# Local pass of the GNN kernel: plain fp32 matmuls on full-precision weights in place of the three-term split product

A Trainium2 kernel in raw Bass, reviewed for correctness before it was run.

## The reference

~~~python
import numpy as np
import jax
import jax.numpy as jnp
def _softmax(x, axis=-1):
    return jax.nn.softmax(x, axis=axis)
def _gelu(x):
    return jax.nn.gelu(x, approximate=True)
def _silu(x):
    return jax.nn.silu(x)
def _sigmoid(x):
    return jax.nn.sigmoid(x)
def _layernorm(x, axis=-1, eps=1e-05):
    m = jnp.mean(x, axis=axis, keepdims=True)
    v = jnp.var(x, axis=axis, keepdims=True)
    return (x - m) / jnp.sqrt(v + eps)
def _scatter_add(tgt, idx, src, axis=0):
    return tgt.at[idx].add(src)
def _segment_sum(src, seg, n):
    return jax.ops.segment_sum(src, seg, n)
kernel_name = 'mk_gnn_resnorm_d2_gnn_r64_321876'
def setup_inputs(seed: int=0):
    np.random.seed(seed)
    _w = jnp.asarray
    def _rec_inputs():
        import jax
        import jax.numpy as jnp
        _gk = jax.random.key(seed)
        x = -0.000202 + 1 * jax.random.normal(jax.random.fold_in(_gk, 1), (50000, 128), jnp.float32)
        src = jax.random.randint(jax.random.fold_in(_gk, 2), (25000,), 0, 50000, jnp.int32)
        dst = jnp.minimum((50000 * jax.random.uniform(jax.random.fold_in(_gk, 3), (25000,)) ** 2.0).astype(jnp.int32), 49999)
        _o = jnp.argsort(dst, stable=True)
        src = src[_o]
        dst = dst[_o]
        edge_attr_32 = 0.000196303 + 1.00016 * jax.random.normal(jax.random.fold_in(_gk, 11), (25000, 32), jnp.float32)
        return (x, src, dst, edge_attr_32)
    x, src, dst, edge_attr_32 = _rec_inputs()
    def _L0_gnn_setup():
        import jax, jax.numpy as jnp
        import numpy as np
        N_NODES = 50000
        N_EDGES = 12500
        NINP = 128
        D2 = 2 * NINP
        EPS = 1e-12
        def _l2norm(x):
            n = jnp.sqrt(jnp.sum(x * x, axis=-1, keepdims=True))
            return x / jnp.maximum(n, EPS)
        def _gcn_conv(x, W, b, src, dst, dinv):
            h = x @ W
            norm = dinv[src] * dinv[dst]
            agg = jax.ops.segment_sum(h[src] * norm[:, None], dst, num_segments=x.shape[0])
            agg = agg + (dinv * dinv)[:, None] * h
            return agg + b
        key = jax.random.key(seed)
        ks = jax.random.split(key, 11)
        s1 = 1.0 / np.sqrt(NINP)
        s2 = 1.0 / np.sqrt(D2)
        return {'node_embedding': jax.random.normal(ks[0], (N_NODES, NINP), jnp.float32), 'edge_index': jax.random.randint(ks[1], (2, N_EDGES), 0, N_NODES, dtype=jnp.int64), 'W1': jax.random.normal(ks[2], (NINP, D2), jnp.float32) * s1, 'b1': jnp.zeros((D2,), jnp.float32), 'Wf1': jax.random.normal(ks[3], (D2, D2), jnp.float32) * s2, 'bf1': jnp.zeros((D2,), jnp.float32), 'Wf2': jax.random.normal(ks[4], (D2, D2), jnp.float32) * s2, 'bf2': jnp.zeros((D2,), jnp.float32), 'W2': jax.random.normal(ks[5], (D2, NINP), jnp.float32) * s2, 'b2': jnp.zeros((NINP,), jnp.float32)}
    _L0_gnn_all = _L0_gnn_setup()
    _L0_gnn_in = {k: v for k, v in _L0_gnn_all.items() if k in ('W1', 'b1', 'Wf1', 'bf1', 'Wf2', 'bf2', 'W2', 'b2')}
    del _L0_gnn_all
    def _L1_gnn_setup():
        import jax, jax.numpy as jnp
        import numpy as np
        N, E = (50000, 12500)
        D_IN, HID, H, C, E_DIM = (128, 128, 4, 32, 32)
        key = jax.random.key(seed)
        ks = jax.random.split(key, 16)
        def lin(k, fan_in, fan_out):
            return jax.random.normal(k, (fan_in, fan_out), jnp.float32) / np.sqrt(fan_in)
        return {'x': jax.random.normal(ks[0], (N, D_IN), jnp.float32), 'edge_index': jax.random.randint(ks[1], (2, E), 0, N, jnp.int32), 'edge_attr': jax.random.normal(ks[2], (E, E_DIM), jnp.float32), 'Wq': lin(ks[3], D_IN, HID), 'bq': jnp.zeros((HID,), jnp.float32), 'Wk': lin(ks[4], D_IN, HID), 'bk': jnp.zeros((HID,), jnp.float32), 'Wv': lin(ks[5], D_IN, HID), 'bv': jnp.zeros((HID,), jnp.float32), 'We': lin(ks[6], E_DIM, HID), 'Wskip': lin(ks[7], D_IN, HID), 'bskip': jnp.zeros((HID,), jnp.float32), 'W1': lin(ks[8], HID, HID), 'b1': jnp.zeros((HID,), jnp.float32), 'W2': lin(ks[9], HID, HID), 'b2': jnp.zeros((HID,), jnp.float32)}
    _L1_gnn_all = _L1_gnn_setup()
    _L1_gnn_in = {k: v for k, v in _L1_gnn_all.items() if k in ('Wq', 'bq', 'Wk', 'bk', 'Wv', 'bv', 'We', 'Wskip', 'bskip', 'W1', 'b1', 'W2', 'b2')}
    del _L1_gnn_all
    return {'x': x, 'src': src, 'dst': dst, 'edge_attr_32': edge_attr_32, 'L0_gnn_W1': _L0_gnn_in['W1'], 'L0_gnn_b1': _L0_gnn_in['b1'], 'L0_gnn_Wf1': _L0_gnn_in['Wf1'], 'L0_gnn_bf1': _L0_gnn_in['bf1'], 'L0_gnn_Wf2': _L0_gnn_in['Wf2'], 'L0_gnn_bf2': _L0_gnn_in['bf2'], 'L0_gnn_W2': _L0_gnn_in['W2'], 'L0_gnn_b2': _L0_gnn_in['b2'], 'L1_gnn_Wq': _L1_gnn_in['Wq'], 'L1_gnn_bq': _L1_gnn_in['bq'], 'L1_gnn_Wk': _L1_gnn_in['Wk'], 'L1_gnn_bk': _L1_gnn_in['bk'], 'L1_gnn_Wv': _L1_gnn_in['Wv'], 'L1_gnn_bv': _L1_gnn_in['bv'], 'L1_gnn_We': _L1_gnn_in['We'], 'L1_gnn_Wskip': _L1_gnn_in['Wskip'], 'L1_gnn_bskip': _L1_gnn_in['bskip'], 'L1_gnn_W1': _L1_gnn_in['W1'], 'L1_gnn_b1': _L1_gnn_in['b1'], 'L1_gnn_W2': _L1_gnn_in['W2'], 'L1_gnn_b2': _L1_gnn_in['b2']}
def reference(x, src, dst, edge_attr_32, L0_gnn_W1, L0_gnn_b1, L0_gnn_Wf1, L0_gnn_bf1, L0_gnn_Wf2, L0_gnn_bf2, L0_gnn_W2, L0_gnn_b2, L1_gnn_Wq, L1_gnn_bq, L1_gnn_Wk, L1_gnn_bk, L1_gnn_Wv, L1_gnn_bv, L1_gnn_We, L1_gnn_Wskip, L1_gnn_bskip, L1_gnn_W1, L1_gnn_b1, L1_gnn_W2, L1_gnn_b2):
    import jax
    import jax.numpy as jnp
    def _L0_gnn_ref(node_embedding, edge_index, W1, b1, Wf1, bf1, Wf2, bf2, W2, b2):
        import jax, jax.numpy as jnp
        import numpy as np
        N_NODES = 50000
        N_EDGES = 12500
        NINP = 128
        D2 = 2 * NINP
        EPS = 1e-12
        def _l2norm(x):
            n = jnp.sqrt(jnp.sum(x * x, axis=-1, keepdims=True))
            return x / jnp.maximum(n, EPS)
        def _gcn_conv(x, W, b, src, dst, dinv):
            h = x @ W
            norm = dinv[src] * dinv[dst]
            agg = jax.ops.segment_sum(h[src] * norm[:, None], dst, num_segments=x.shape[0])
            agg = agg + (dinv * dinv)[:, None] * h
            return agg + b
        src, dst = (edge_index[0], edge_index[1])
        n = node_embedding.shape[0]
        deg = jax.ops.segment_sum(jnp.ones(src.shape[0], node_embedding.dtype), dst, num_segments=n) + 1.0
        dinv = jax.lax.rsqrt(deg)
        x = _gcn_conv(node_embedding, W1, b1, src, dst, dinv)
        x = _l2norm(x)
        def f(z):
            z1 = _gcn_conv(z, Wf1, bf1, src, dst, dinv)
            z1 = _l2norm(z1)
            return _gcn_conv(z1, Wf2, bf2, src, dst, dinv) + z
        k1 = f(x)
        k2 = f(x + 0.5 * k1)
        k3 = f(x + 0.5 * k2)
        k4 = f(x + k3)
        x = x + (k1 + 2.0 * k2 + 2.0 * k3 + k4) / 6.0
        return _gcn_conv(x, W2, b2, src, dst, dinv)
    def _L1_gnn_ref(x, edge_index, edge_attr, Wq, bq, Wk, bk, Wv, bv, We, Wskip, bskip, W1, b1, W2, b2):
        import jax, jax.numpy as jnp
        import numpy as np
        N, E = (50000, 12500)
        D_IN, HID, H, C, E_DIM = (128, 128, 4, 32, 32)
        src, dst = (edge_index[0], edge_index[1])
        n = x.shape[0]
        q = (x @ Wq + bq).reshape(n, H, C)
        k = (x @ Wk + bk).reshape(n, H, C)
        v = (x @ Wv + bv).reshape(n, H, C)
        e = (edge_attr @ We).reshape(-1, H, C)
        kj = k[src] + e
        vj = v[src] + e
        alpha = jnp.einsum('ehc,ehc->eh', q[dst], kj) / np.sqrt(C)
        amax = jax.ops.segment_max(alpha, dst, num_segments=n)
        amax = jnp.where(jnp.isfinite(amax), amax, 0.0)
        ex = jnp.exp(alpha - amax[dst])
        denom = jax.ops.segment_sum(ex, dst, num_segments=n)
        alpha = ex / (denom[dst] + 1e-16)
        agg = jax.ops.segment_sum(vj * alpha[:, :, None], dst, num_segments=n)
        out = agg.reshape(n, HID) + (x @ Wskip + bskip)
        h = jax.nn.gelu(out @ W1 + b1, approximate=True)
        h = jax.nn.gelu(h @ W2 + b2, approximate=True)
        return out + h
    edge_index = jnp.stack([src, dst])
    x = _layernorm(x + _L0_gnn_ref(x, edge_index, L0_gnn_W1, L0_gnn_b1, L0_gnn_Wf1, L0_gnn_bf1, L0_gnn_Wf2, L0_gnn_bf2, L0_gnn_W2, L0_gnn_b2), axis=-1)
    x = _layernorm(x + _L1_gnn_ref(x, edge_index, edge_attr_32, L1_gnn_Wq, L1_gnn_bq, L1_gnn_Wk, L1_gnn_bk, L1_gnn_Wv, L1_gnn_bv, L1_gnn_We, L1_gnn_Wskip, L1_gnn_bskip, L1_gnn_W1, L1_gnn_b1, L1_gnn_W2, L1_gnn_b2), axis=-1)
    return x
_drawn_inputs = setup_inputs
def setup_inputs(seed=0):
    import zlib
    import numpy as np
    out = dict(_drawn_inputs(seed))
    spreads = {'L0_gnn_b1': (0.0, 0.364),
     'L0_gnn_bf1': (0.0, 0.1),
     'L0_gnn_bf2': (0.0, 0.1),
     'L0_gnn_b2': (0.0, 0.1),
     'L1_gnn_bq': (0.0, 0.731),
     'L1_gnn_bk': (0.0, 0.8),
     'L1_gnn_bv': (0.0, 0.1),
     'L1_gnn_bskip': (0.0, 0.1),
     'L1_gnn_b1': (0.0, 0.308),
     'L1_gnn_b2': (0.0, 0.1)}
    factors = {}
    for name, (base, spread) in spreads.items():
        noise = np.random.default_rng([zlib.crc32(name.encode()), seed]).standard_normal(out[name].shape)
        drawn = base * np.exp(spread * noise) if base else spread * noise
        out[name] = jnp.asarray(drawn.astype(out[name].dtype))
    for name, factor in factors.items():
        out[name] = (out[name] * factor).astype(out[name].dtype)
    return out
~~~

## The kernel before

This version passed the check below.

Parts that the change does not touch are left out, as marked.

~~~python
import concourse.bass as bass
from concourse import mybir
F32 = mybir.dt.float32
F32R = mybir.dt.float32r
BF16 = mybir.dt.bfloat16
I32 = mybir.dt.int32
ALU = mybir.AluOpType
ACT = mybir.ActivationFunctionType
AX = mybir.AxisListType
P = 128
NODES, EDGES = 50000, 25000
D, H2 = 128, 256
HEADS, HC, ED = 4, 32, 32
TE = -(-EDGES // P)
TL = -(-(-(-NODES // P) - TE) // 8) * 8
TN = TE + TL
SLOTS, NPAD = TE * P, TN * P
FILL = NPAD
XW = D + 2
NONE = 1 << 28
L2_EPS, LN_EPS, DEN_EPS = 1e-12, 1e-5, 1e-16
NEG = -3.0e38
RK = (0.5, 0.5, 1.0)
# ... lines 24 to 53 left out
class Phase:
# ... lines 55 to 75 left out
    def ring_end(self, name, s):
        return self.base.get(name + str(s), 0) + self.rate[name + "*"] * len(range(s, self.count, self.ring))
def staggered(eng, blocks, size, early, steps):
    def there(b, q):
        return not isinstance(b, int) or (0 <= b < blocks if early[q] else 0 < b <= blocks)
# ... lines 81 to 100 left out
class StaggerPhase:
    def __init__(self, counts, blocks, early, rates):
        self.base, self.rates, self.blocks, self.early = dict(counts.total), rates, blocks, early
        for name, r in rates.items():
# ... lines 105 to 131 left out
def gnn_kernel(nc, a, out):
    tensors = {}
    def sb(name, shape, dt=F32):
        return nc.alloc_sbuf_tensor(name, list(shape), dt)
    def dram(name, shape, dt=F32):
        return nc.dram_tensor(name, list(shape), dt, kind="Internal").ap()
    class Sems(dict):
        def __missing__(self, name):
            self[name] = nc.alloc_semaphore(name)
            return self[name]
    S = Sems()
# ... lines 143 to 160 left out
    src_row1 = sb("src_row1", [P, TE], I32)
    src_row = sb("src_row", [P, TE], I32)
    dst_row = sb("dst_row", [P, TE], I32)
    dinv = sb("dinv", [P, TE])
    node_of = sb("node_of", [P, TN], I32)
    src_i = sb("src_i", [P, TE], I32)
    dst_i = sb("dst_i", [P, TE], I32)
    zero_i = sb("zero_i", [P, TE], I32)
    free_i = sb("free_i", [P, TE], I32)
    slot_id_i = sb("slot_id_i", [P, TE], I32)
    node_pos = sb("node_pos", [P, TN], I32)
    for name, ks, width in (("w1", 1, H2), ("wf1", 2, H2), ("wf2", 2, H2), ("w2", 2, D)):
        tensors[name + "_hi"] = sb(name + "_hi", [P, ks, width], F32R)
        tensors[name + "_lo"] = sb(name + "_lo", [P, ks, width], F32R)
    for name, width in (("b1", H2), ("bf1", H2), ("bf2", H2), ("b2", D)) + tuple((f"bf2_{r}", H2) for r in range(4)):
        tensors[name] = sb(name, [P, width])
    ones_r = sb("ones_r", [P, P], F32R)
    bf2_parts = sb("bf2_parts", [P, H2], F32R)
    psum = [nc.alloc_psum_tensor(f"bank{i}", [P, 512], F32) for i in range(8)]
    m = dict(locals(), **tensors)
    prepare(nc, a, S, counts, m)
    local_pass(nc, a, S, counts, m)
    if a.get("stop") == "local":
        return m
    coupled_stages(nc, a, S, counts, m)
# ... lines 186 to 189 left out
def prepare(nc, a, S, counts, m):
# ... lines 191 to 193 left out
    def sb(name, shape, dt=F32):
        return ctx.enter_context(nc.sbuf_tensor(name, list(shape), dt))
    with ctx:
# ... lines 197 to 235 left out
        NV = [0]
        with nc.Block() as block:
# ... lines 238 to 262 left out
            def _(pool):
# ... lines 264 to 267 left out
                nc.gpsimd.iota(cols[:], [[1, TN]], base=0, channel_multiplier=0,
                               allow_small_or_imprecise_dtypes=True).then_inc(S["masks"], 1)
                nc.gpsimd.iota(part[:], [[0, 1]], base=0, channel_multiplier=1,
                               allow_small_or_imprecise_dtypes=True).then_inc(S["masks"], 1)
                nc.gpsimd.iota(node_f[:], [[P, TN]], base=0, channel_multiplier=1,
                               allow_small_or_imprecise_dtypes=True).then_inc(S["masks"], 1)
                pool.wait_ge(S["filled"], 2)
                nc.gpsimd.affine_select(ident[:], ident[:], [[-1, P]], ALU.not_equal, 1.0, base=0,
# ... lines 276 to 341 left out
        with nc.Block() as block:
            @block.vector
            def _(dve):
# ... lines 345 to 355 left out
                v.tensor_copy(tmp[:], tmp[:]).then_inc(S["alone"], 1)
                def prefix(vec, width, name, total_psum, within_psum, res):
                    dve.wait_ge(S[name], 1)
                    link(v.memset(tmp2[:], 0.0))
# ... lines 360 to 455 left out
def edge_tables(nc, S, counts, m, pool):
# ... lines 457 to 460 left out
    def gather(index, table, result, bound, prefill=None):
        pg = counts.phase(turns, {"index_set": 1, "gathered*": 64, "kept": 1}, ring=2)
        def ask(j, s):
# ... lines 464 to 469 left out
            for i in range(4):
                pool.indirect_dma_start(
                    out=got[:, s, i:i + 1], out_offset=None, in_=table,
                    in_offset=bass.IndirectOffsetOnAxis(ap=stage_a[:, s, i:i + 1], axis=0),
                    bounds_check=bound, oob_is_err=False).then_inc(S[f"gathered{s}"], 16)
        def keep(j, s):
            pool_wait(pool, S[f"gathered{s}"], pg.ring_at("gathered", j, s), S["apart"])
# ... lines 477 to 482 left out
    def put(j, s):
# ... lines 484 to 488 left out
        for i in range(4):
            pool.indirect_dma_start(
                out=m["free_tab"], in_=stage_b[:, s, i:i + 1], in_offset=None,
                out_offset=bass.IndirectOffsetOnAxis(ap=stage_a[:, s, i:i + 1], axis=0),
                bounds_check=SLOTS - 1, oob_is_err=False).then_inc(S[f"scattered{s}"], 16)
    skewed(pool, turns, [(0, put)], ring=2)
    for s in range(2):
        pool.wait_ge(S[f"scattered{s}"], pf.ring_end("scattered", s))
    rank_f, far_f = m["rank_f"], m["far_f"]
    def link(ins, n):
        ins.then_inc(S["pool_linked"], 1)
        pool.wait_ge(S["pool_linked"], n)
    link(g.tensor_copy(rank_f[:], m["src_row1"][:]), 1)
    link(g.tensor_scalar(far_f[:], rank_f[:], float(FILL), float(NONE), ALU.is_lt, ALU.mult), 2)
    link(g.tensor_scalar(rank_f[:], rank_f[:], float(-FILL), 0.0, ALU.add, ALU.max), 3)
    link(g.tensor_tensor(rank_f[:], rank_f[:], far_f[:], ALU.add), 4)
    link(g.tensor_copy(free_i[:], rank_f[:]), 5)
    gather(free_i, m["free_tab"], m["src_row"], SLOTS - 1, prefill=m["src_row1"])
def split_weights(nc, a, S, m):
    parts = [("w1", 1, H2, "L0_gnn_W1"), ("wf1", 2, H2, "L0_gnn_Wf1"), ("wf2", 2, H2, "L0_gnn_Wf2"),
             ("w2", 2, D, "L0_gnn_W2")]
    with nc.sbuf_tensor("w_in", [P, 4, 2, H2], F32) as w_in, nc.sbuf_tensor("b_rest", [P, H2], F32) as b_rest:
        with nc.Block() as block:
            @block.sync
            def _(sp):
                for n, (name, ks, width, key) in enumerate(parts):
                    sp.dma_start(w_in[:, n, 0:ks, 0:width], a[key].rearrange("(k p) n -> p k n", p=P)
                                 ).then_inc(S["weights_in"], 16)
                for name, key, width in (("b1", "L0_gnn_b1", H2), ("bf1", "L0_gnn_bf1", H2),
                                         ("bf2", "L0_gnn_bf2", H2), ("b2", "L0_gnn_b2", D)):
                    sp.dma_start(m[name][:], a[key].partition_broadcast(P)).then_inc(S["biases_in"], 16)
                sp.wait_ge(S["biases_in"], 64)
            @block.scalar
            def _(act):
                act.wait_ge(S["weights_in"], 64)
                for n, (name, ks, width, _) in enumerate(parts):
                    last = nc.scalar.activation(m[name + "_hi"][:, 0:ks, :], w_in[:, n, 0:ks, 0:width], ACT.Copy)
                last.then_inc(S["w_hi"], 1)
                act.wait_ge(S["biases_in"], 64)
                nc.scalar.activation(m["bf2_parts"][:], m["bf2"][:], ACT.Copy).then_inc(S["b_hi"], 1)
            @block.vector
            def _(dve):
                dve.wait_ge(S["weights_in"], 64)
                dve.wait_ge(S["w_hi"], 1)
                dve.wait_ge(S["biases_in"], 64)
                for r, s in enumerate((0.5, 0.5, 1.0, 1 / 6)):
                    nc.vector.tensor_scalar(m[f"bf2_{r}"][:], m["bf2"][:], s, None, ALU.mult)
                for n, (name, ks, width, _) in enumerate(parts):
                    nc.vector.tensor_tensor(m[name + "_lo"][:, 0:ks, :], w_in[:, n, 0:ks, 0:width],
                                            m[name + "_hi"][:, 0:ks, :].bitcast(F32), ALU.subtract)
                nc.vector.tensor_scalar(m["ones_r"][:], m["ident"][:], 0.0, 1.0, ALU.mult, ALU.add)
                dve.wait_ge(S["b_hi"], 1)
                nc.vector.tensor_tensor(b_rest[:], m["bf2"][:], m["bf2_parts"][:].bitcast(F32), ALU.subtract
                                        ).then_inc(S["b_split"], 1)
                dve.wait_ge(S["b_split"], 1)
                nc.vector.tensor_scalar(b_rest[:], b_rest[:], m["ident"][:, 1:2], None, ALU.mult
                                        ).then_inc(S["b_split"], 1)
                dve.wait_ge(S["b_split"], 2)
                nc.vector.scalar_tensor_tensor(m["bf2_parts"][:], m["bf2_parts"][:].bitcast(F32), m["ident"][:, 0:1],
                                               b_rest[:], ALU.mult, ALU.add)
def product(nc, out, hi, lo, w_hi, w_lo, ks, bias=None):
    n, last = 0, None
    for x, w in ((hi, w_hi), (hi, w_lo), (lo, w_hi)):
        for k in range(ks):
            last = nc.tensor.matmul(out, x(k), w[:, k, :], start=(n == 0), stop=(n == 3 * ks - 1 and not bias))
            n += 1
    if bias:
        last = nc.tensor.matmul(out, bias[0][:], bias[1][:], start=False, stop=True)
    return last
def local_pass(nc, a, S, counts, m):
    from contextlib import ExitStack
    ctx = ExitStack()
    def sb(name, shape, dt=F32):
        return ctx.enter_context(nc.sbuf_tensor(name, list(shape), dt))
    G, C = 4, 10
    R = 2 * G
    Q = G * C
    blocks = TL // (2 * G)
    kind = ["first"] + ["mid", "end"] * 4 + ["last"]
# ... lines 568 to 573 left out
    with ctx:
        m["stage_a"] = sb("stage_a", [P, 2, 4], I32)
        m["stage_b"] = sb("stage_b", [P, 2, 4], I32)
        m["got"] = sb("got", [P, 2, 4], I32)
        m["rank_f"] = sb("rank_f", [P, TE])
        m["far_f"] = sb("far_f", [P, TE])
        x_in = sb("lx_in", [P, R, 2, XW])
        x_add = sb("lx_add", [P, R, 2, D])
        z = [sb(f"lz{i}", [P, R, 2, H2]) for i in range(4)]
        t = sb("lt", [P, R, 2, H2])
        xf = sb("lxf", [P, R, 2, H2])
        x1 = sb("lx1", [P, R, 2, D])
        rest = sb("lrest", [P, R, 2, H2])
        x_hi = sb("lx_hi", [P, 4, 2, H2], F32R)
        x_lo = sb("lx_lo", [P, 4, 2, H2], F32R)
        squares = sb("lsquares", [P, 4, 2, H2])
        ss = sb("lss", [P, R, 2])
        root = sb("lroot", [P, R, 2])
        inv = sb("linv", [P, R, 2])
        inv2 = sb("linv2", [P, R, 2])
        stats = sb("lstats", [P, R, 2, 6])
        mv = sb("lmv", [P, R, 2, 2])
        source = {0: None, 9: xf}
        target, table = {0: z[0], 9: x1}, {0: m["z_tab"][0], 9: m["x1_tab"]}
        for r in range(4):
            source[2 * r + 1], target[2 * r + 1], table[2 * r + 1] = z[r], t, m["t_tab"][r]
            source[2 * r + 2] = t
            target[2 * r + 2] = z[r + 1] if r < 3 else xf
            table[2 * r + 2] = m["z_tab"][r + 1] if r < 3 else m["xf_tab"]
        def out_name(h, too):
            return f"stored_too{h}" if too else f"stored{h}"
        def store_class(c):
            return 1 if kind[c] == "mid" else 0
        normed = [1 if kind[layer[q]] in ("first", "mid") else 0 for q in range(Q)]
        rooted = [1 if kind[layer[q]] != "end" else 0 for q in range(Q)]
        one = [1] * Q
        rates = {
            "turned": one, "high": one, "low": one, "product": one, "taken": one,
            "rest_set": [[0, 0, 0, 0, 1, 0, 1, 0, 3, 1][layer[q]] for q in range(Q)],
            "rest_begun": [1 if layer[q] in (2, 8) else 0 for q in range(Q)],
            "chain": [2 if kind[layer[q]] == "last" else 0 for q in range(Q)],
            "squared": normed, "clamped": rooted, "rooted": rooted, "inverted": [5 * x for x in rooted],
            "done_act": normed, "done": [1 if kind[layer[q]] == "last" else 0 for q in range(Q)],
        }
        ph = StaggerPhase(counts, blocks, early, rates)
        turns_of = [len(range(odd, blocks, 2)) for odd in range(2)]
        base = dict(counts.total)
        for odd in range(2):
            for g in range(G):
                h = odd * G + g
# ... lines 624 to 640 left out
        def done(b, q):
            name = {"end": "taken", "last": "done"}.get(kind[layer[q]], "done_act")
            return S[name], ph.at(name, b, q)
        def bank(b, q):
            return (q // 2 if isinstance(b, int) and b in (0, blocks) else q) % 4
        def tiles(b, q):
            return bass.ds((block_of(b, q) * G + group[q]) * 2 + TE, 2)
        with nc.Block() as block:
# ... lines 649 to 652 left out
            def _(sp):
                def load(b, q, odd):
# ... lines 655 to 658 left out
                    if before:
                        sp.wait_ge(S["taken"], ph.at("taken", *before))
                    sp.dma_start(x_in[:, h, :, :], m["x_tab"].rearrange("(t p) c -> p t c", p=P)[:, tiles(b, q), :]
                                 ).then_inc(S[f"own_in{h}"], 16)
# ... lines 663 to 680 left out
                        sp.wait_ge(S[f"stored{h}"], counts.total[f"stored{h}"])
                        sp.wait_ge(S[f"stored_too{h}"], counts.total[f"stored_too{h}"])
            @block.tensor
            def _(pe):
                def turn(b, q, odd):
                    c, h = layer[q], odd * G + group[q]
                    if c == 0:
                        pe.wait_ge(S[f"own_in{h}"], landed(f"own_in{h}", block_of(b, q), odd, 1, 1))
                    else:
                        pe.wait_ge(*done(*slot(b, q, c - 1)))
                    prev = ph.back(b, q, 4)
                    if prev:
                        pe.wait_ge(S["low"], ph.at("low", *prev))
                    src = x_in if c == 0 else source[c]
                    for k in range(1 if c == 0 else 2):
                        for i in range(2):
                            last = nc.tensor.transpose(psum[bank(b, q)][:, k * H2 + i * P:k * H2 + (i + 1) * P],
                                                       src[:, h, i, k * P:(k + 1) * P], ident[:])
                    last.then_inc(S["turned"], 1)
                def multiply(b, q, odd):
                    c, n = layer[q], bank(b, q)
                    pe.wait_ge(S["high"], ph.at("high", b, q))
                    pe.wait_ge(S["low"], ph.at("low", b, q))
                    prev = ph.back(b, q, 4)
                    if prev:
                        pe.wait_ge(S["taken"], ph.at("taken", *prev))
                    w, ks, width = {"first": ("w1", 1, H2), "mid": ("wf1", 2, H2), "end": ("wf2", 2, H2),
                                    "last": ("w2", 2, D)}[kind[c]]
                    for i in range(2):
                        last = product(nc, psum[4 + n][:, i * width:(i + 1) * width],
                                       lambda k: x_hi[:, n, k, i * P:(i + 1) * P],
                                       lambda k: x_lo[:, n, k, i * P:(i + 1) * P],
                                       m[w + "_hi"], m[w + "_lo"], ks,
                                       (m["ones_r"], m["bf2_parts"]) if kind[c] == "end" else None)
                    last.then_inc(S["product"], 1)
                staggered(pe, blocks, Q, early, [(0, turn), (2, multiply)])
            @block.scalar
            def _(act):
                def high(b, q, odd):
                    n = H2 if layer[q] == 0 else 2 * H2
                    k = bank(b, q)
                    act.wait_ge(S["turned"], ph.at("turned", b, q))
                    prev = ph.back(b, q, 4)
                    if prev:
                        act.wait_ge(S["product"], ph.at("product", *prev))
                    nc.scalar.activation(x_hi[:, k].rearrange("p k n -> p (k n)")[:, 0:n], psum[k][:, 0:n],
                                         ACT.Copy).then_inc(S["high"], 1)
                def begin_rest(b, q, odd):
                    c, h = layer[q], odd * G + group[q]
                    if c not in (2, 8):
                        return
                    act.wait_ge(S["done_act"], ph.at("done_act", *slot(b, q, 0)))
                    if c == 8:
                        act.wait_ge(S["taken"], ph.at("taken", *slot(b, q, 6)))
                    else:
                        before = slot_two_back(b, q, 9)
                        if before:
                            act.wait_ge(S["taken"], ph.at("taken", *before))
                    nc.scalar.activation(rest[:, h, :, :], z[0][:, h, :, :], ACT.Copy, scale=1.5 if c == 2 else -1 / 3
                                         ).then_inc(S["rest_begun"], 1)
                def scale(b, q, odd):
                    if not normed[q]:
                        return
# ... lines 744 to 748 left out
                    last.then_inc(S["done_act"], 1)
                def square(b, q, odd):
                    if not normed[q]:
                        return
                    c, h = layer[q], odd * G + group[q]
                    act.wait_ge(S["taken"], ph.at("taken", b, q))
                    for i in range(2):
                        last = nc.scalar.activation(squares[:, bank(b, q), i, :], target[c][:, h, i, :], ACT.Square,
                                                    accum_out=ss[:, h, i:i + 1])
                    last.then_inc(S["squared"], 1)
                def take_root(b, q, odd):
                    if not rooted[q]:
                        return
                    h = odd * G + group[q]
                    act.wait_ge(S["clamped"], ph.at("clamped", b, q))
                    nc.scalar.activation(root[:, h, :], ss[:, h, :], ACT.Sqrt).then_inc(S["rooted"], 1)
                staggered(act, blocks, Q, early, [(0, high), (6, scale), (1, begin_rest), (4, square), (5, take_root)])
            @block.vector
            def _(dve):
                def invert(b, q, odd):
                    if not rooted[q]:
                        return
                    c, h = layer[q], odd * G + group[q]
                    dve.wait_ge(S["rooted"], ph.at("rooted", b, q))
                    v.reciprocal(inv[:, h, :], root[:, h, :]).then_inc(S["inverted"], 1)
                    dve.wait_ge(S["inverted"], ph.at("inverted", b, q, 1))
                    v.tensor_tensor(inv2[:, h, :], inv[:, h, :], inv[:, h, :], ALU.mult).then_inc(S["inverted"], 1)
                    dve.wait_ge(S["inverted"], ph.at("inverted", b, q, 2))
                    v.tensor_tensor(inv2[:, h, :], inv2[:, h, :], ss[:, h, :], ALU.mult).then_inc(S["inverted"], 1)
                    dve.wait_ge(S["inverted"], ph.at("inverted", b, q, 3))
                    v.tensor_scalar(inv2[:, h, :], inv2[:, h, :], -0.5, 1.5, ALU.mult, ALU.add
                                    ).then_inc(S["inverted"], 1)
                    dve.wait_ge(S["inverted"], ph.at("inverted", b, q, 4))
                    v.tensor_tensor(inv[:, h, :], inv[:, h, :], inv2[:, h, :], ALU.mult).then_inc(S["inverted"], 1)
                    if kind[c] == "last":
                        dve.wait_ge(S["inverted"], ph.at("inverted", b, q))
                        for i in range(2):
                            last = v.tensor_scalar(x1[:, h, i, :], x1[:, h, i, :], mv[:, h, i, 0:1], inv[:, h, i:i + 1],
                                                   ALU.subtract, ALU.mult)
                        last.then_inc(S["done"], 1)
                def low(b, q, odd):
                    n = H2 if layer[q] == 0 else 2 * H2
                    k = bank(b, q)
                    dve.wait_ge(S["high"], ph.at("high", b, q))
                    v.tensor_tensor(x_lo[:, k].rearrange("p k n -> p (k n)")[:, 0:n], psum[k][:, 0:n],
                                    x_hi[:, k].rearrange("p k n -> p (k n)")[:, 0:n].bitcast(F32),
                                    ALU.subtract).then_inc(S["low"], 1)
                def bias(name, width):
                    return m[name][:].unsqueeze(1).to_broadcast([P, 2, width])
                def add_rest(b, q, odd):
                    c, h = layer[q], odd * G + group[q]
                    if kind[c] == "end":
                        r = c // 2 - 1
                        if r in (1, 2):
                            v.scalar_tensor_tensor(rest[:, h, :, :], z[r][:, h, :, :], RK[r], z[0][:, h, :, :],
                                                   ALU.mult, ALU.add).then_inc(S["rest_set"], 1)
                        elif r == 3:
                            dve.wait_ge(S["rest_begun"], ph.at("rest_begun", b, q))
                            for n, s in enumerate((1 / 3, 2 / 3, 0.5)):
# ... lines 808 to 811 left out
                    elif kind[c] == "last":
                        dve.wait_ge(S[f"others_in{h}"], landed(f"others_in{h}", block_of(b, q), odd, 1, 1))
                        v.tensor_tensor(rest[:, h, :, 0:D], x_add[:, h, :, :], bias("b2", D), ALU.add
                                        ).then_inc(S["rest_set"], 1)
                def take(b, q, odd):
                    c, h, n = layer[q], odd * G + group[q], bank(b, q)
                    y = psum[4 + n][:, 0:2 * H2].rearrange("p (i n) -> p i n", i=2)
# ... lines 819 to 826 left out
                    if kind[c] == "end":
# ... lines 828 to 830 left out
                        else:
                            dve.wait_ge(S["rest_set"], ph.at("rest_set", b, q))
                        dve.wait_ge(S["product"], ph.at("product", b, q))
                        v.scalar_tensor_tensor(out, y, b_scale, rest[:, h, :, :], ALU.mult, ALU.add
                                               ).then_inc(S["taken"], 1)
                    elif kind[c] == "last":
                        dve.wait_ge(S["rest_set"], ph.at("rest_set", b, q))
                        dve.wait_ge(S["product"], ph.at("product", b, q))
                        v.tensor_tensor(out, psum[4 + n][:, 0:2 * D].rearrange("p (i n) -> p i n", i=2),
                                        rest[:, h, :, 0:D], ALU.add).then_inc(S["taken"], 1)
                        dve.wait_ge(S["taken"], ph.at("taken", b, q))
                        for i in range(2):
                            last = v.bn_stats(stats[:, h, i, :], out[:, i, :])
# ... lines 844 to 848 left out
                    else:
                        if c == 0:
                            v.tensor_copy(m["node_of"][:, tiles(b, q)], x_in[:, h, :, D])
                        dve.wait_ge(S["product"], ph.at("product", b, q))
                        v.tensor_tensor(out, y, bias({"first": "b1", "mid": "bf1"}[kind[c]], H2), ALU.add
                                        ).then_inc(S["taken"], 1)
                def clamp(b, q, odd):
                    h = odd * G + group[q]
                    if kind[layer[q]] == "last":
                        dve.wait_ge(S["chain"], ph.at("chain", b, q))
                        v.tensor_scalar(ss[:, h, :], mv[:, h, :, 1], LN_EPS, None, ALU.add
                                        ).then_inc(S["clamped"], 1)
                    elif normed[q]:
                        dve.wait_ge(S["squared"], ph.at("squared", b, q))
                        v.tensor_scalar(ss[:, h, :], ss[:, h, :], L2_EPS ** 2, None, ALU.max
                                        ).then_inc(S["clamped"], 1)
                staggered(dve, blocks, Q, early, [(6, invert), (5, clamp), (1, low), (3, add_rest), (3, take)])
def coupled_stages(nc, a, S, counts, m):
    from contextlib import ExitStack
    ctx = ExitStack()
    def sb(name, shape, dt=F32):
        t = ctx.enter_context(nc.sbuf_tensor(name, list(shape), dt))
        m[name] = t
        return t
    with ctx:
        sb("c_own", [P, 4, 2, H2])
        sb("c_rows", [P, 4, 2, H2])
        sb("c_sums", [P, 4, 2, P])
        for i in range(4):
# ... lines 878 to 897 left out
def coupled_stage(nc, S, counts, m, kind, r, source, target, others):
# ... lines 899 to 923 left out
    def past(j, n):
        return not isinstance(j, int) or j >= n
    def tiles(table, j, width):
        return table.rearrange("(t p) c -> p t c", p=P)[:, bass.ds(j * 2, 2), 0:width]
    def row_width(t):
        return t[:, :, :, 0:XW] if first else t
    with nc.Block() as block:
        @block.sync
        def _(sp):
# ... lines 933 to 943 left out
            def load_others(j, s):
                if past(j, 4):
                    sp.wait_ge(S["taken"], ph.at("taken", j - 4))
                for n, table in enumerate(others):
                    width = D if final else H2
# ... lines 949 to 963 left out
        def _(pool):
            def gather(j, s):
# ... lines 966 to 977 left out
                if first:
                    for i in range(2):
# ... lines 980 to 983 left out
                        ).then_inc(S[f"{own_in}{s}"], 16)
            def invert(j, s):
                if final:
                    pool_wait(pool, S["chain"], ph.at("chain", j), S["apart"])
# ... lines 988 to 1009 left out
        def _(pe):
            def add_up(i):
                def step(j, s):
# ... lines 1013 to 1017 left out
                    nc.tensor.matmul(psum[s % 2][:, i * win:(i + 1) * win], sums[:, s, i, :], rows[:, s, i, 0:win],
                                     start=True, stop=True).then_inc(S["summed"], 1)
                return step
            def turn(j, s):
                pe.wait_ge(S["u_set"], ph.at("u_set", j))
                if past(j, 2):
                    pe.wait_ge(S["low"], ph.at("low", j - 2))
                for k in range(ks):
                    for i in range(2):
                        last = nc.tensor.transpose(psum[2 + s % 2][:, k * H2 + i * P:k * H2 + (i + 1) * P],
                                                   u[:, s % 2, i, k * P:(k + 1) * P], ident[:])
                last.then_inc(S["turned"], 1)
            def multiply(j, s):
                pe.wait_ge(S["low"], ph.at("low", j))
                if past(j, 2):
                    pe.wait_ge(S["taken"], ph.at("taken", j - 2))
                for i in range(2):
                    last = product(nc, psum[4 + s % 2][:, i * wout:(i + 1) * wout],
                                   lambda k: x_hi[:, s % 2, k, i * P:(i + 1) * P],
                                   lambda k: x_lo[:, s % 2, k, i * P:(i + 1) * P], m[w + "_hi"], m[w + "_lo"], ks)
                last.then_inc(S["product"], 1)
            skewed(pe, pairs, [(0, add_up(0)), (2, turn), (0, add_up(1)), (3, multiply)])
        @block.scalar
        def _(act):
            n = ks * H2
            def high(j, s):
                act.wait_ge(S["turned"], ph.at("turned", j))
                if past(j, 2):
                    act.wait_ge(S["product"], ph.at("product", j - 2))
                nc.scalar.activation(x_hi[:, s % 2].rearrange("p k n -> p (k n)")[:, 0:n], psum[2 + s % 2][:, 0:n],
                                     ACT.Copy).then_inc(S["high"], 1)
            def scale(j, s):
                act.wait_ge(S["inverted"], ph.at("inverted", j))
                for i in range(2):
                    last = nc.scalar.activation(y[:, s, i, :], y[:, s, i, :], ACT.Copy, scale=inv[:, s, i:i + 1])
                last.then_inc(S["done"], 1)
            def square(j, s):
                act.wait_ge(S["taken"], ph.at("taken", j))
                if past(j, 1):
                    act.wait_ge(S["squared"], ph.at("squared", j - 1))
# ... lines 1058 to 1074 left out
        def _(dve):
# ... lines 1076 to 1104 left out
            def add_own(j, s):
                dve.wait_ge(S["summed"], ph.at("summed", j))
                dve.wait_ge(S[f"{own_in}{s}"], ph.ring_at(own_in, j, s))
                if past(j, 2):
                    dve.wait_ge(S["turned"], ph.at("turned", j - 2))
                if first:
                    v.tensor_copy(dinv[:, bass.ds(j * 2, 2)], own[:, s, :, D + 1])
# ... lines 1112 to 1122 left out
                last.then_inc(S["u_set"], 1)
            def low(j, s):
                n = ks * H2
                dve.wait_ge(S["high"], ph.at("high", j))
                v.tensor_tensor(x_lo[:, s % 2].rearrange("p k n -> p (k n)")[:, 0:n], psum[2 + s % 2][:, 0:n],
                                x_hi[:, s % 2].rearrange("p k n -> p (k n)")[:, 0:n].bitcast(F32),
                                ALU.subtract).then_inc(S["low"], 1)
            def add_rest(j, s):
                dve.wait_ge(S[f"others_in{s}"], ph.ring_at("others_in", j, s))
                count = [0]
# ... lines 1133 to 1148 left out
                if end:
# ... lines 1150 to 1153 left out
                    last.then_inc(S["rest_set"], 1)
            def take(j, s):
                bank, pr = psum[4 + s % 2], rest[:, s % 2, :, :]
                if past(j, 4):
                    dve.wait_ge(S[f"stored{s}"], ph.ring_at("stored", j, s, back=1))
                if normed:
                    dve.wait_ge(S["product"], ph.at("product", j))
                    for i in range(2):
                        last = v.scalar_tensor_tensor(y[:, s, i, :], bank[:, i * H2:(i + 1) * H2],
                                                      dinv[:, bass.ds(j * 2 + i, 1)], m[{"first": "b1", "mid": "bf1"}[kind]][:],
                                                      ALU.mult, ALU.add)
                    last.then_inc(S["taken"], 1)
                    return
                dve.wait_ge(S["rest_set"], ph.at("rest_set", j))
                dve.wait_ge(S["product"], ph.at("product", j))
                by = scale_ if end else dinv
                for i in range(2):
                    last = v.scalar_tensor_tensor(y[:, s, i, 0:wout], bank[:, i * wout:(i + 1) * wout],
                                                  by[:, bass.ds(j * 2 + i, 1)], pr[:, i, 0:wout], ALU.mult, ALU.add)
                last.then_inc(S["taken"], 1)
                if final:
                    dve.wait_ge(S["taken"], ph.at("taken", j))
                    for i in range(2):
                        last = v.bn_stats(m["stats"][:, s, i, :], y[:, s, i, 0:D])
# ... lines 1178 to 1194 left out
def attention(nc, a, S, counts, m):
    from contextlib import ExitStack
    ctx = ExitStack()
    def sb(name, shape, dt=F32):
        t = ctx.enter_context(nc.sbuf_tensor(name, list(shape), dt))
        m[name] = t
        return t
    with ctx:
# ... lines 1203 to 1213 left out
        with nc.sbuf_tensor("run_max", [P, SLOTS // 32], F32) as run_max:
# ... lines 1215 to 1218 left out
def scores(nc, a, S, counts, m):
    from contextlib import ExitStack
    ctx = ExitStack()
    def sb(name, shape, dt=F32):
        return ctx.enter_context(nc.sbuf_tensor(name, list(shape), dt))
# ... lines 1224 to 1230 left out
    with ctx:
# ... lines 1232 to 1239 left out
        with nc.Block() as block:
            @block.sync
            def _(sp):
                for n, key in enumerate(("Wk", "Wv", "Wq")):
                    sp.dma_start(m["w_kvq"][:, n * D:(n + 1) * D], a["L1_gnn_" + key]).then_inc(S["a_weights"], 16)
                for n in range(2):
                    sp.dma_start(m["w_edge"][0:ED, n * D:(n + 1) * D], a["L1_gnn_We"]).then_inc(S["a_weights"], 16)
# ... lines 1247 to 1249 left out
                for name, key in (("w_skip", "Wskip"), ("w_up", "W1"), ("w_down", "W2")):
                    sp.dma_start(m[name][:], a["L1_gnn_" + key]).then_inc(S["a_weights"], 16)
                for name, key in (("b_skip", "bskip"), ("b_up", "b1"), ("b_down", "b2")):
                    sp.dma_start(m[name][:], a["L1_gnn_" + key].unsqueeze(1)).then_inc(S["a_weights"], 16)
                def load(j, s):
                    if past(j, 4):
# ... lines 1256 to 1367 left out
def run_maxima(nc, a, S, m, run_max):
    from contextlib import ExitStack
    ctx = ExitStack()
    def sb(name, shape, dt=F32):
        return ctx.enter_context(nc.sbuf_tensor(name, list(shape), dt))
# ... lines 1373 to 1450 left out
def weighted_sums(nc, S, counts, m):
    from contextlib import ExitStack
    ctx = ExitStack()
    def sb(name, shape, dt=F32):
        return ctx.enter_context(nc.sbuf_tensor(name, list(shape), dt))
# ... lines 1456 to 1585 left out
def finish(nc, S, counts, m, pairs, tile0, coupled):
    from contextlib import ExitStack
    ctx = ExitStack()
    def sb(name, shape, dt=F32):
        return ctx.enter_context(nc.sbuf_tensor(name, list(shape), dt))
# ... lines 1591 to 1746 left out
def kernel(**inputs):
# ... lines 1748 to 1771 left out
    a = {n[3:]: nc.dram_tensor(n, v.shape, mybir.dt.from_np(v.dtype), kind="ExternalInput").ap()
         for n, v in arrays.items()}
    out = nc.dram_tensor("out_dram", [NODES, D], F32, kind="ExternalOutput").ap()
# ... lines 1775 to 1778 left out
~~~

## The change

The local pass stops splitting each transposed activation into a rounded part and a remainder. ScalarE now copies the transposed tile once into an fp32 buffer `xt`, and TensorE multiplies it by the unsplit weights, kept resident as `w1_w`, `wf1_w`, `wf2_w` and `w2_w`. This removes the `low` step from VectorE and replaces the `high` and `low` semaphores by one `copied` semaphore. The coupled stages keep the split weights, and one shared load fills both forms.

~~~diff
--- before.py
+++ after.py
@@ -169,8 +169,9 @@
     free_i = sb("free_i", [P, TE], I32)
     slot_id_i = sb("slot_id_i", [P, TE], I32)
     node_pos = sb("node_pos", [P, TN], I32)
     for name, ks, width in (("w1", 1, H2), ("wf1", 2, H2), ("wf2", 2, H2), ("w2", 2, D)):
+        tensors[name + "_w"] = sb(name + "_w", [P, ks, width])
         tensors[name + "_hi"] = sb(name + "_hi", [P, ks, width], F32R)
         tensors[name + "_lo"] = sb(name + "_lo", [P, ks, width], F32R)
     for name, width in (("b1", H2), ("bf1", H2), ("bf2", H2), ("b2", D)) + tuple((f"bf2_{r}", H2) for r in range(4)):
         tensors[name] = sb(name, [P, width])
@@ -506,14 +507,14 @@
     gather(free_i, m["free_tab"], m["src_row"], SLOTS - 1, prefill=m["src_row1"])
 def split_weights(nc, a, S, m):
     parts = [("w1", 1, H2, "L0_gnn_W1"), ("wf1", 2, H2, "L0_gnn_Wf1"), ("wf2", 2, H2, "L0_gnn_Wf2"),
              ("w2", 2, D, "L0_gnn_W2")]
-    with nc.sbuf_tensor("w_in", [P, 4, 2, H2], F32) as w_in, nc.sbuf_tensor("b_rest", [P, H2], F32) as b_rest:
+    with nc.sbuf_tensor("b_rest", [P, H2], F32) as b_rest:
         with nc.Block() as block:
             @block.sync
             def _(sp):
                 for n, (name, ks, width, key) in enumerate(parts):
-                    sp.dma_start(w_in[:, n, 0:ks, 0:width], a[key].rearrange("(k p) n -> p k n", p=P)
+                    sp.dma_start(m[name + "_w"][:], a[key].rearrange("(k p) n -> p k n", p=P)
                                  ).then_inc(S["weights_in"], 16)
                 for name, key, width in (("b1", "L0_gnn_b1", H2), ("bf1", "L0_gnn_bf1", H2),
                                          ("bf2", "L0_gnn_bf2", H2), ("b2", "L0_gnn_b2", D)):
                     sp.dma_start(m[name][:], a[key].partition_broadcast(P)).then_inc(S["biases_in"], 16)
@@ -521,9 +522,9 @@
             @block.scalar
             def _(act):
                 act.wait_ge(S["weights_in"], 64)
                 for n, (name, ks, width, _) in enumerate(parts):
-                    last = nc.scalar.activation(m[name + "_hi"][:, 0:ks, :], w_in[:, n, 0:ks, 0:width], ACT.Copy)
+                    last = nc.scalar.activation(m[name + "_hi"][:, 0:ks, :], m[name + "_w"][:], ACT.Copy)
                 last.then_inc(S["w_hi"], 1)
                 act.wait_ge(S["biases_in"], 64)
                 nc.scalar.activation(m["bf2_parts"][:], m["bf2"][:], ACT.Copy).then_inc(S["b_hi"], 1)
             @block.vector
@@ -533,9 +534,9 @@
                 dve.wait_ge(S["biases_in"], 64)
                 for r, s in enumerate((0.5, 0.5, 1.0, 1 / 6)):
                     nc.vector.tensor_scalar(m[f"bf2_{r}"][:], m["bf2"][:], s, None, ALU.mult)
                 for n, (name, ks, width, _) in enumerate(parts):
-                    nc.vector.tensor_tensor(m[name + "_lo"][:, 0:ks, :], w_in[:, n, 0:ks, 0:width],
+                    nc.vector.tensor_tensor(m[name + "_lo"][:, 0:ks, :], m[name + "_w"][:],
                                             m[name + "_hi"][:, 0:ks, :].bitcast(F32), ALU.subtract)
                 nc.vector.tensor_scalar(m["ones_r"][:], m["ident"][:], 0.0, 1.0, ALU.mult, ALU.add)
                 dve.wait_ge(S["b_hi"], 1)
                 nc.vector.tensor_tensor(b_rest[:], m["bf2"][:], m["bf2_parts"][:].bitcast(F32), ALU.subtract
@@ -551,8 +552,14 @@
     for x, w in ((hi, w_hi), (hi, w_lo), (lo, w_hi)):
         for k in range(ks):
             last = nc.tensor.matmul(out, x(k), w[:, k, :], start=(n == 0), stop=(n == 3 * ks - 1 and not bias))
             n += 1
+    if bias:
+        last = nc.tensor.matmul(out, bias[0][:], bias[1][:], start=False, stop=True)
+    return last
+def full_product(nc, out, x, w, ks, bias=None):
+    for k in range(ks):
+        last = nc.tensor.matmul(out, x(k), w[:, k, :], start=(k == 0), stop=(k == ks - 1 and not bias))
     if bias:
         last = nc.tensor.matmul(out, bias[0][:], bias[1][:], start=False, stop=True)
     return last
 def local_pass(nc, a, S, counts, m):
@@ -583,10 +590,9 @@
         t = sb("lt", [P, R, 2, H2])
         xf = sb("lxf", [P, R, 2, H2])
         x1 = sb("lx1", [P, R, 2, D])
         rest = sb("lrest", [P, R, 2, H2])
-        x_hi = sb("lx_hi", [P, 4, 2, H2], F32R)
-        x_lo = sb("lx_lo", [P, 4, 2, H2], F32R)
+        xt = sb("lxt", [P, 4, 2, H2])
         squares = sb("lsquares", [P, 4, 2, H2])
         ss = sb("lss", [P, R, 2])
         root = sb("lroot", [P, R, 2])
         inv = sb("linv", [P, R, 2])
@@ -607,9 +613,9 @@
         normed = [1 if kind[layer[q]] in ("first", "mid") else 0 for q in range(Q)]
         rooted = [1 if kind[layer[q]] != "end" else 0 for q in range(Q)]
         one = [1] * Q
         rates = {
-            "turned": one, "high": one, "low": one, "product": one, "taken": one,
+            "turned": one, "copied": one, "product": one, "taken": one,
             "rest_set": [[0, 0, 0, 0, 1, 0, 1, 0, 3, 1][layer[q]] for q in range(Q)],
             "rest_begun": [1 if layer[q] in (2, 8) else 0 for q in range(Q)],
             "chain": [2 if kind[layer[q]] == "last" else 0 for q in range(Q)],
             "squared": normed, "clamped": rooted, "rooted": rooted, "inverted": [5 * x for x in rooted],
@@ -689,43 +695,40 @@
                     else:
                         pe.wait_ge(*done(*slot(b, q, c - 1)))
                     prev = ph.back(b, q, 4)
                     if prev:
-                        pe.wait_ge(S["low"], ph.at("low", *prev))
+                        pe.wait_ge(S["copied"], ph.at("copied", *prev))
                     src = x_in if c == 0 else source[c]
                     for k in range(1 if c == 0 else 2):
                         for i in range(2):
                             last = nc.tensor.transpose(psum[bank(b, q)][:, k * H2 + i * P:k * H2 + (i + 1) * P],
                                                        src[:, h, i, k * P:(k + 1) * P], ident[:])
                     last.then_inc(S["turned"], 1)
                 def multiply(b, q, odd):
                     c, n = layer[q], bank(b, q)
-                    pe.wait_ge(S["high"], ph.at("high", b, q))
-                    pe.wait_ge(S["low"], ph.at("low", b, q))
+                    pe.wait_ge(S["copied"], ph.at("copied", b, q))
                     prev = ph.back(b, q, 4)
                     if prev:
                         pe.wait_ge(S["taken"], ph.at("taken", *prev))
                     w, ks, width = {"first": ("w1", 1, H2), "mid": ("wf1", 2, H2), "end": ("wf2", 2, H2),
                                     "last": ("w2", 2, D)}[kind[c]]
                     for i in range(2):
-                        last = product(nc, psum[4 + n][:, i * width:(i + 1) * width],
-                                       lambda k: x_hi[:, n, k, i * P:(i + 1) * P],
-                                       lambda k: x_lo[:, n, k, i * P:(i + 1) * P],
-                                       m[w + "_hi"], m[w + "_lo"], ks,
+                        last = full_product(nc, psum[4 + n][:, i * width:(i + 1) * width],
+                                       lambda k: xt[:, n, k, i * P:(i + 1) * P], m[w + "_w"], ks,
                                        (m["ones_r"], m["bf2_parts"]) if kind[c] == "end" else None)
                     last.then_inc(S["product"], 1)
                 staggered(pe, blocks, Q, early, [(0, turn), (2, multiply)])
             @block.scalar
             def _(act):
-                def high(b, q, odd):
+                def copy(b, q, odd):
                     n = H2 if layer[q] == 0 else 2 * H2
                     k = bank(b, q)
                     act.wait_ge(S["turned"], ph.at("turned", b, q))
                     prev = ph.back(b, q, 4)
                     if prev:
                         act.wait_ge(S["product"], ph.at("product", *prev))
-                    nc.scalar.activation(x_hi[:, k].rearrange("p k n -> p (k n)")[:, 0:n], psum[k][:, 0:n],
-                                         ACT.Copy).then_inc(S["high"], 1)
+                    nc.scalar.activation(xt[:, k].rearrange("p k n -> p (k n)")[:, 0:n], psum[k][:, 0:n],
+                                         ACT.Copy).then_inc(S["copied"], 1)
                 def begin_rest(b, q, odd):
                     c, h = layer[q], odd * G + group[q]
                     if c not in (2, 8):
                         return
@@ -761,9 +764,9 @@
                         return
                     h = odd * G + group[q]
                     act.wait_ge(S["clamped"], ph.at("clamped", b, q))
                     nc.scalar.activation(root[:, h, :], ss[:, h, :], ACT.Sqrt).then_inc(S["rooted"], 1)
-                staggered(act, blocks, Q, early, [(0, high), (6, scale), (1, begin_rest), (4, square), (5, take_root)])
+                staggered(act, blocks, Q, early, [(0, copy), (6, scale), (1, begin_rest), (4, square), (5, take_root)])
             @block.vector
             def _(dve):
                 def invert(b, q, odd):
                     if not rooted[q]:
@@ -785,15 +788,8 @@
                         for i in range(2):
                             last = v.tensor_scalar(x1[:, h, i, :], x1[:, h, i, :], mv[:, h, i, 0:1], inv[:, h, i:i + 1],
                                                    ALU.subtract, ALU.mult)
                         last.then_inc(S["done"], 1)
-                def low(b, q, odd):
-                    n = H2 if layer[q] == 0 else 2 * H2
-                    k = bank(b, q)
-                    dve.wait_ge(S["high"], ph.at("high", b, q))
-                    v.tensor_tensor(x_lo[:, k].rearrange("p k n -> p (k n)")[:, 0:n], psum[k][:, 0:n],
-                                    x_hi[:, k].rearrange("p k n -> p (k n)")[:, 0:n].bitcast(F32),
-                                    ALU.subtract).then_inc(S["low"], 1)
                 def bias(name, width):
                     return m[name][:].unsqueeze(1).to_broadcast([P, 2, width])
                 def add_rest(b, q, odd):
                     c, h = layer[q], odd * G + group[q]
@@ -861,9 +857,9 @@
                     elif normed[q]:
                         dve.wait_ge(S["squared"], ph.at("squared", b, q))
                         v.tensor_scalar(ss[:, h, :], ss[:, h, :], L2_EPS ** 2, None, ALU.max
                                         ).then_inc(S["clamped"], 1)
-                staggered(dve, blocks, Q, early, [(6, invert), (5, clamp), (1, low), (3, add_rest), (3, take)])
+                staggered(dve, blocks, Q, early, [(6, invert), (5, clamp), (3, add_rest), (3, take)])
 def coupled_stages(nc, a, S, counts, m):
     from contextlib import ExitStack
     ctx = ExitStack()
     def sb(name, shape, dt=F32):
~~~

## The check

The check is the build for the chip, then a run in the instruction-level simulator with its race detector on. The run must end, and the outputs must be finite and agree with the reference within bounds. The ways it can end:

A. it passes
B. a data race: two accesses to the same memory (SBUF, PSUM or DRAM) that nothing orders, a PSUM bank conflict among them
C. a semaphore race: a wait that different increments can meet, or an increment or clear that is not ordered with a wait and can change what the wait sees
D. deadlock or hang: instructions wait on each other for ever, whether the build finds the cycle, the simulator stops, or the run times out
E. NaN or inf turns up in an output or on the way
F. wrong values: finite, but they differ from the reference by more than the check allows
G. a read of memory that was never written or still holds another tile's data, or an access out of bounds
H. the build refuses the kernel: no space, an operand or instruction that the hardware rules do not allow, or a check of the builder such as low-precision accumulation
I. the chip stops the program with an error

## The review, before the run

**`xt`.** ScalarE writes it in `copy` and TensorE reads it in `multiply`. The read waits `ph.at("copied", b, q)`. The rewrite four slots later waits `ph.at("product", *prev)`. Safe.

**PSUM banks 0-3.** The transposes write them and only ScalarE reads them now. `turn` waits `ph.at("copied", *prev)`, so the bank is free. Safe.

**PSUM banks 4-7.** `multiply` still waits `taken` four slots back. Safe.

**Counts.** `copied` has rate `one` and a single `then_inc` per slot on ScalarE. `high` and `low` leave the local rates, so the coupled stages start from a smaller base. Their increments drop by the same amount. Consistent.

**Shapes.** For layer 0, 256 columns fill `xt[:, k]` at k = 0 and `ks` is 1. Other layers use 512 columns and `ks` 2. The weight DMA shapes equal `[P, ks, width]`.

**Space.** The resident weights add 1+2+2+1 = 6 KiB per partition. The local pass drops one 8 KiB buffer, and the 8 KiB `w_in` is gone. Later stages carry 6 KiB more; their sizes are only partly shown.

**Matmul forms.** Plain fp32 operands are already used in `add_up`. The fp32r bias matmul closes the same group with `start=False`. Numerics can only improve.

**Order that the removed step carried.** `low` waited `high`, which waited `turned`, which followed TensorE's wait on `own_in{h}`. VectorE ran `low(q)` two trips before `take(q)`. Every `take` therefore followed the landing of its `x_in` tile without naming that semaphore.

- `squares` and `ss`: `clamp(q-4)` waits `squared` before `take(q)` on VectorE, and `square(q)` waits `taken(q)`. No dependence on `low`.
- `inv`, `t` and `z`: ordered through `done_act` or `taken`, then `turn`, then `product`. No dependence on `low`.
- `x_add`: VectorE waits `others_in{h}` itself.
- `x_in`: in `take` for layer 0, `v.tensor_copy(m["node_of"][:, tiles(b, q)], x_in[:, h, :, D])` stands before `dve.wait_ge(S["product"], ph.at("product", b, q))`. No shown line makes VectorE wait `own_in{h}`.

**Working the `x_in` case.** In steady state an earlier slot covers it. TensorE runs `turn(q)` on trip q and `multiply(q-1)` on trip q+1, so `product(q-1)` follows the `own_in` wait for q. `take(q-1)` waits that product before `take(q)` starts. With only every second slot active, `turn(q)` still precedes `multiply(q-2)` inside trip q.

The first active slot has no predecessor. In block 0, `invert` and `clamp` have nothing to do before the first `take`, and `add_rest` does nothing for kind `first`. No VectorE instruction precedes the staggered steps in this block. VectorE therefore reaches the first `tensor_copy` with no wait on the load.

The SP load into `x_in[:, h]` has only just been issued. A DMA costs about 2 µs, by the Trainium skill's page "DMA: Bandwidth & Descriptors". VectorE's read and the DMA's write of column `D` are unordered. The stale value would also become a node number in `node_of`.

The omitted opening lines of `take` could hold an `own_in` wait. In the old version such a wait was redundant, and those lines more likely hold the store waits for the target buffers.

The bytes probably belonged to tensors of `prepare`, so a race report is likelier than a NaN or a never-written read.

**Least trusted place:** the layer-0 `tensor_copy` out of `x_in` in `take`, at the first slot.

Chances: A 0.15, B 0.67, C 0.01, D 0.02, E 0.03, F 0.02, G 0.04, H 0.05, I 0.01.

Forecast: B

## The result

The version read memory that it had not written, or went out of bounds.

~~~text
RuntimeError: Attempt to read data for sbuf tensor lx_in (id: 85) accessed memory that's potentially conflicting with
  - dst_f (line 196, 
~~~

## The repair

A later version passed the same check. Against the failing version:

~~~diff
--- before.py
+++ after.py
@@ -837,21 +837,21 @@
                         dve.wait_ge(S["taken"], ph.at("taken", b, q))
                         for i in range(2):
                             last = v.bn_stats(stats[:, h, i, :], out[:, i, :])
                         last.then_inc(S["chain"], 1)
                         pool_wait(dve, S["chain"], ph.at("chain", b, q, 1), S["apart"])
                         for i in range(2):
                             last = v.bn_aggr(mv[:, h, i, :], stats[:, h, i, :])
                         last.then_inc(S["chain"], 1)
                     else:
+                        dve.wait_ge(S["product"], ph.at("product", b, q))
                         if c == 0:
                             v.tensor_copy(m["node_of"][:, tiles(b, q)], x_in[:, h, :, D])
-                        dve.wait_ge(S["product"], ph.at("product", b, q))
                         v.tensor_tensor(out, y, bias({"first": "b1", "mid": "bf1"}[kind[c]], H2), ALU.add
                                         ).then_inc(S["taken"], 1)
                 def clamp(b, q, odd):
                     h = odd * G + group[q]
                     if kind[layer[q]] == "last":
                         dve.wait_ge(S["chain"], ph.at("chain", b, q))
                         v.tensor_scalar(ss[:, h, :], mv[:, h, :, 1], LN_EPS, None, ALU.add
                                         ).then_inc(S["clamped"], 1)
                     elif normed[q]:
~~~

## Why

**The fault.** In `take`, layer 0 reads the freshly loaded tile before any wait that covers the load:

`v.tensor_copy(m["node_of"][:, tiles(b, q)], x_in[:, h, :, D])`

The next line is `dve.wait_ge(S["product"], ph.at("product", b, q))`, one instruction too late. The change did not touch either line. It removed the step that had protected the copy.

**What protected it before.** VectorE ran `(1, low)` two steps ahead of `(3, take)` for the same slot. `low` waited `high`. ScalarE raised `high` only after `turned`. TensorE raised `turned` only after `pe.wait_ge(S[f"own_in{h}"], ...)`. So VectorE learned of the load through a semaphore that never named it. With `low` gone, the VectorE list is `(6, invert), (5, clamp), (3, add_rest), (3, take)`.

**Order of events.** For the first active slot of block 0, `invert` and `clamp` have no earlier slot to serve, and `add_rest` does nothing for kind `first`. VectorE then reaches the copy with no wait on `own_in{h}`, and the DMA into `x_in[:, h]` has not written its bytes. Later slots are covered by the `product` wait of the preceding `take`, as long as active slots lie at most two apart. That rests on the step offsets; the body of `staggered` and the lists of slots are left out.

**The message.** It names `lx_in`, which is `x_in`, and `dst_f (line 196`. The change inserts one line above `prepare`, so the `return` of the `sb` helper in `prepare` moves from line 195 to 196. `dst_f` is therefore a tensor of `prepare`, and `lx_in` took over its address. The load had not yet claimed the bytes, so the simulator refused the read as one of another tensor's data. This is case G.

**The repair.** The only edit moves the `product` wait above the `if c == 0:` copy. `multiply` raises `product` for this slot. It comes after `turn` of the same slot on TensorE, and `turn` waited `own_in{h}`. The copy now follows the landing of the tile. This is a true ordering, so it cures the fault. It costs no new semaphore and changes no count, because the same wait already stood before the `tensor_tensor` below. The later version passed the same check.

The `c == 0` copy is the only instruction whose place relative to the wait changed. The slots of kind `mid` behave as before. The resident weights, `full_product`, `xt` and the `copied` semaphore stay as they were in the failing version, so they are not the cause.

**Not settled.** The message is cut off before it names the instruction or the trip. The reading above comes from the tensor names, the line number and the repair. How many slots could have read early was not run.

## On a chip

Yes, it could do harm: by the Trainium skill's "Trainium Architecture — The Big Picture", engines are ordered only by semaphores, so VectorE could copy column `D` before the load lands and put leftover bytes into `node_of` as node numbers. That also rests on the code; no chip run is shown, and nothing shown says the chip would report it.

## The review in hindsight

The review found the cause: the layer-0 `tensor_copy` in `take` at the first slot, left uncovered when `low` went away. It then chose the wrong letter, B in place of G.

The step that went wrong is "The bytes probably belonged to tensors of `prepare`, so a race report is likelier than a NaN or a never-written read." The premise was right, and the tool message confirms it with `dst_f`. The conclusion runs the wrong way. For this `tensor_copy`, bytes that still belong to an earlier tensor are what the simulator refuses to read, and G covers "still holds another tile's data".

The code held the evidence. `lx_in` is allocated in `local_pass` by `nc.sbuf_tensor` through `ctx`, after the tensors of `prepare` were allocated the same way in an earlier scope. At the first active slot nothing orders a write of `x_in` before the read, so an early read meets the old owner before any overlap with the load can be judged. That made the ownership check the likely first failure.

The step that found the cause was sound: list every order that the removed `low` carried, then test each reader on the first slot, where no predecessor covers it.

## What to carry to other kernels

When a change removes a step from an engine, list every wait that step carried and check each later read and write on that engine for a wait that still covers it. Work the first active trip by hand, because later trips may be covered by a predecessor's wait that the first trip lacks. Where an unguarded read such as this `tensor_copy` meets a buffer's first use at an address that an earlier scope gave up, and runs before the load has claimed the bytes, expect the simulator to refuse the read for ownership, even if the root cause is a missing order.
